# A change to a kernel

A Trainium2 kernel in raw Bass. Each change is traced through the code before it is run; then its result is given, and at the end why.

## The inputs

From the reference program:

~~~python
kernel_name = 'mk_gnn_preln_d1_gnn_r8_7d2c9c'
~~~

The reference program's inputs, by name, type and shape:

~~~text
x: float32 [6250, 128]
src: int32 [100000]
dst: int32 [100000]
edge_type_8: int32 [100000]
node_type_8: int32 [6250]
L0_gnn_Wk: float32 [2, 8, 128, 128]
L0_gnn_Wq: float32 [2, 8, 128, 128]
L0_gnn_Wv: float32 [2, 8, 128, 128]
L0_gnn_Wa: float32 [2, 8, 128, 128]
L0_gnn_pri: float32 [2, 8, 8]
L0_gnn_Watt: float32 [2, 8, 8, 16, 16]
L0_gnn_Wmsg: float32 [2, 8, 8, 16, 16]
L0_gnn_skip: float32 [2, 8]
L0_gnn_ln_g: float32 [2, 128]
L0_gnn_ln_b: float32 [2, 128]
L0_gnn_Wff: float32 [128, 128]
L0_gnn_bff: float32 [128]
~~~

## The kernel

This version passes the check below. Parts that the changes do not touch are left out, as marked.

~~~python
import concourse.bass as bass
from concourse import mybir
from contextlib import ExitStack
F32 = mybir.dt.float32
BF16 = mybir.dt.bfloat16
I32 = mybir.dt.int32
ALU = mybir.AluOpType
ACT = mybir.ActivationFunctionType
AX = mybir.AxisListType
P = 128
N = 6250
E = 100000
D = 128
H = 8
HS = D // H
TN = 8
R = 8
L = 2
NT = 50
NP = NT * P
G = 14
GH = G * H
B = 56
U = 4
T = B * G
EP = T * P
Q = 112
K7 = T // Q
W = K7 * P
NB = 16
BIG = 1e30
# ... lines 32 to 42 left out
def constants(nc, sb, sem):
    c = {}
    c["ident"] = sb("ident", [P, P])
    c["row"] = sb("row_iota", [P, P])
    c["before"] = sb("before", [P, P])
    c["ones"] = sb("ones", [P, P])
    c["tile_mask"] = sb("tile_mask", [GH, G])
    c["head_of_row"] = sb("head_of_row", [GH, H])
# ... lines 51 to 56 stand in the diff
        def _(pool):
# ... lines 58 to 64 stand in the diff
            g.affine_select(out=c["before"][:, :], in_=one[:, :], compare_op=ALU.is_ge, fill=0.0, base=-1,
                            pattern=[[1, P]], channel_multiplier=-1).then_inc(made, 1)
            g.affine_select(out=c["head_of_feature"][:, :], in_=one[0:H, :], compare_op=ALU.is_ge, fill=0.0,
# ... lines 68 to 81 stand in the diff
                                    c["ident"][0:GH, 0:GH].rearrange("p (g h) -> p h g", h=H),
                                    axis=AX.X, op=ALU.add).then_inc(copied, 1)
    return c
def edge_lists(nc, sem, dst, src, etype, edge_dst, edge_key, unsorted):
    full = E // W
    rest = E - full * W
    loaded, filled, keyed, stored, counted, summed = (sem(f"lists_{x}") for x in (
        "loaded", "filled", "keyed", "stored", "counted", "summed"))
    with ExitStack() as st:
        sb = lambda n, s, d=F32: st.enter_context(nc.sbuf_tensor(n, s, d))
# ... lines 92 to 94 left out
        ps = st.enter_context(nc.psum_tensor("l_ps", [1, 1], F32))
# ... lines 96 to 131 left out
def edge_sort(nc, c, sem, edge_dst, edge_key, unsorted, slots):
    s = Signals(sem, "sort")
    C1, C2 = 10, 6
    with ExitStack() as st:
        sb = lambda n, sh, d=F32: st.enter_context(nc.sbuf_tensor(f"s_{n}", sh, d))
        dst, key = sb("dst", [P, T], I32), sb("key", [P, T], I32)
        dstf, number = sb("dstf", [P, T]), sb("number", [P, T])
        after, diag, same = sb("after", [P, P]), sb("diag", [P, P]), sb("same", [P, P])
        zero, count, run = sb("zero", [P, NT]), sb("count", [P, NT]), sb("run", [P, NT])
        col, rank, total, held, place = (sb(n, [P, 1]) for n in ("col", "rank", "total", "held", "place"))
        idx, key_c, to, to1 = (sb(n, [P, 1], I32) for n in ("idx", "key_c", "to", "to1"))
        ps = st.enter_context(nc.psum_tensor("s_ps", [P, P], F32))
# ... lines 144 to 150 left out
        with nc.Block() as block:
# ... lines 152 to 168 left out
                    def then(ins, wait=True):
                        k[0] += 1
                        ins.then_inc(s["dv"], 1)
                        if wait:
                            dve.wait_ge(s["dv"], at + k[0])
# ... lines 174 to 178 left out
                    then(v.tensor_tensor(after[:, :], after[:, :], c["ident"][:, :], ALU.subtract))
# ... lines 180 to 186 left out
                        then(v.tensor_scalar(diag[:, :], c["ident"][:, :], col[:, 0:1], None, ALU.mult))
# ... lines 188 to 220 left out
                    nc.tensor.matmul(ps1[:, :], c["before"][:, :], run[:, NT - 1:NT], start=True, stop=True).then_inc(s["pe"], 1)
            @block.gpsimd
            def _(pool):
                g = nc.gpsimd
                at = lambda ap: bass.IndirectOffsetOnAxis(ap=ap[:, 0:1], axis=0)
                def ready():
                    pool.sem_inc(s["go"], 1)
                with where_unsorted(pool):
# ... lines 229 to 241 left out
                    with pool.Fori(0, T) as t:
# ... lines 243 to 247 left out
                        g.indirect_dma_start(out=edge_dst.rearrange("(e o) -> e o", o=1), out_offset=at(to1), in_=idx[:, :],
                                             in_offset=None).then_inc(s["put"], 16)
                        g.indirect_dma_start(out=edge_key.rearrange("(e o) -> e o", o=1), out_offset=at(to), in_=key_c[:, :],
                                             in_offset=None).then_inc(s["put"], 16)
                        pool.wait_ge(s["put"], (t * 2 + T + 2) * 16)
                        ready()
                    pool.wait_ge(s["put"], 16 * 3 * T)
                    ready()
def edge_tables(nc, c, sem, x, ntype, edge_dst, edge_key, tab, scratch):
    s = Signals(sem, "tables")
    with ExitStack() as st:
        sb = lambda n, sh, d=F32: st.enter_context(nc.sbuf_tensor(n, sh, d))
        cur, prev, key, lo_i, hi_i = (sb(f"e_{n}", [Q, W], I32) for n in ("cur", "prev", "key", "lo_i", "hi_i"))
        start, cid, rank, keyf, lo, hi = (sb(f"e_{n}", [Q, W]) for n in ("start", "cid", "rank", "keyf", "lo", "hi"))
        base, w0 = sb("e_base", [Q, 1]), sb("e_w0", [Q, K7])
        w0_i = sb("e_w0_i", [Q, K7], I32)
# ... lines 264 to 273 stand in the diff
        xr = sb("e_xr", [P, NT, XW])
        ps_t = [st.enter_context(nc.psum_tensor(f"e_ps_t{u}", [P, K7 + 1, P], F32)) for u in range(2)]
        ps_h = st.enter_context(nc.psum_tensor("e_ps_h", [P, NT], F32))
        ps_s = st.enter_context(nc.psum_tensor("e_ps_s", [P, 256], F32))
# ... lines 278 to 284 stand in the diff
                sp.dma_start(cur[:, :], edge_dst[1:EP + 1].rearrange("(p w) -> p w", w=W)).then_inc(s["loaded"], 16)
                sp.dma_start(prev[:, :], edge_dst[0:EP].rearrange("(p w) -> p w", w=W)).then_inc(s["loaded"], 16)
                sp.dma_start(key[:, :], edge_key.rearrange("(p w) -> p w", w=W)).then_inc(s["loaded"], 16)
# ... lines 288 to 294 left out
                w0_d = scratch["w0"].rearrange("(b s) -> b s", s=NB)
                with nc.allow_non_contiguous_dma(reason="a few words, once"):
                    sp.dma_start(w0_d[:, 0:K7], w0_i[0:Q:2, :]).then_inc(s["stored"], 16)
                    sp.dma_start(w0_d[:, K7:G], w0_i[1:Q:2, :]).then_inc(s["stored"], 16)
                    sp.dma_start(w0_d[:, G:NB], w0_i[0:Q:2, 0:NB - G]).then_inc(s["stored"], 16)
# ... lines 300 to 306 stand in the diff
                rank_d = scratch["rank"].rearrange("(b g o e) -> g o b e", g=G, e=P, o=1)
                for g in range(G):
                    sp.dma_start(lrb[g * H:(g + 1) * H, :, :], rank_d[g].to_broadcast([H, B, P])).then_inc(s["lrb_in"], 16)
                sp.wait_ge(s["rows_in"], 48)
            @block.vector
            def _(dve):
                v = nc.vector
                n = [0]
                def did(ins):
                    ins.then_inc(s["dv"], 1)
                    n[0] += 1
                def then(ins):
                    did(ins)
                    dve.wait_ge(s["dv"], n[0])
# ... lines 321 to 326 left out
                did(v.tensor_copy(hi[:, :], hi_i[:, :]))
                then(v.tensor_tensor_scan(cid[:, :], start[:, :], start[:, :], 0.0, ALU.add, ALU.max))
                dve.wait_ge(s["pe"], 1)
                then(v.tensor_scalar(cid[:, :], cid[:, :], ps_s[0:Q, 0:1], -1.0, ALU.add, ALU.add))
                c3 = cid[:, :].rearrange("p (k e) -> p k e", e=P)
                r3 = rank[:, :].rearrange("p (k e) -> p k e", e=P)
                s3 = start[:, :].rearrange("p (k e) -> p k e", e=P)
# ... lines 334 to 350 stand in the diff
                    v.tensor_tensor(hot_lo[u][:, :, :], row_b[:, :].rearrange("p (o e) -> p o e", o=1).to_broadcast([P, G, P]),
                                    lo_t[:, bass.ds(b * G, G)].rearrange("p (g o) -> p g o", o=1).to_broadcast([P, G, P]),
                                    ALU.is_equal).then_inc(s["hot"], 1)
                hots(0, 0, None)
                hots(1, 1, None)
                with dve.Fori(1, HALF) as i:
                    hots(i * 2, 0, i)
                    hots(i * 2 + 1, 1, i)
                dve.wait_ge(s["counted"], B + 1)
# ... lines 360 to 406 left out
            def _(act):
                def hots(b, u, i):
# ... lines 409 to 414 left out
                    nc.scalar.activation(hot_hi[u][:, :, :], off, ACT.Relu, bias=c["ones"][:, 0:1], scale=-1.0).then_inc(s["hot_hi"], 1)
                hots(0, 0, None)
                hots(1, 1, None)
                with act.Fori(1, HALF) as i:
# ... lines 419 to 421 left out
            def _(pool):
                g = nc.gpsimd
                g.memset(xr[:, :, :], 0.0).then_inc(s["filled"], 1)
# ... lines 425 to 430 stand in the diff
                        pool.wait_ge(s["hot_hi"], b - 1)
                    g.tensor_tensor(off_hi[u][:, :, :], row_b[:, 0:NT].rearrange("p (o e) -> p o e", o=1).to_broadcast([P, G, NT]),
                                    hi_t[:, bass.ds(b * G, G)].rearrange("p (g o) -> p g o", o=1).to_broadcast([P, G, NT]),
# ... lines 434 to 444 left out
def node_stage(nc, c, s, put_out, spent, l, tab, scratch, acc, weights, out):
    q_out, h_out = ([s[f"{x}_out{u}"] for u in range(2)] if l < L else None for x in "qh")
    first, last = l == 0, l == L
    PAIRS = NT // 2
    P2 = 2 * P
    HALF_R = R * 2 * HS
# ... lines 451 to 454 left out
    with ExitStack() as st:
        sb = lambda n, sh, d=F32: st.enter_context(nc.sbuf_tensor(f"n{l}_{n}", sh, d))
        pb = lambda n, sh: st.enter_context(nc.psum_tensor(f"n{l}_{n}", sh, F32))
# ... lines 458 to 474 left out
        ids = [sb(f"ids{u}", [P, 1], I32) for u in range(2)]
        ps_turn = pb("ps_turn", [P, 2, 256])
        if not last:
# ... lines 478 to 484 left out
            ps_kv, ps_q, ps_rel = pb("ps_kv", [P, 2, P2]), pb("ps_q", [P, 2, 256]), pb("ps_rel", [P, 4, 2, HALF_R])
# ... lines 486 to 490 left out
        def over(engine, step):
            start, stop = 1, PAIRS - 4
            for p in range(-LIN, start):
                step(p, p % 2, p // 2)
            with engine.Fori(0, (stop - start) // 2) as i:
                for n in range(2):
                    step(i * 2 + (start + n), (start + n) % 2, i + (start + n) // 2)
            for p in range(stop, PAIRS):
                step(p, p % 2, p // 2)
        def real(p):
            return not isinstance(p, int) or 0 <= p < PAIRS
        def early(p, n):
            return isinstance(p, int) and p < n
        def pair(a, p):
            return a[:, bass.ds(p * 2, 2), :]
# ... lines 506 to 514 left out
        with nc.Block() as block:
# ... lines 516 to 519 left out
                def did(ins):
                    ins.then_inc(s["dv"], 1)
                    n[0] += 1
                def then(ins):
                    did(ins)
                    dve.wait_ge(s["dv"], n[0])
# ... lines 526 to 572 left out
                    def then(ins, wait=True):
                        k[0] += 1
                        ins.then_inc(s["norm"], 1)
                        if wait:
                            dve.wait_ge(s["norm"], p * NORM + k[0])
# ... lines 578 to 660 left out
                    load(xr[:, :, :], tiles(scratch["rows"]), s["rows"])
# ... lines 662 to 728 left out
                def turned(p, u):
                    act.wait_ge(s["turn"], p + 1)
                    if not early(p, 2):
                        act.wait_ge(s["y_ps"], p * 2 - 2)
                    a.activation(ht[u][:, :, :], ps_turn[:, 0, :].rearrange("p (t n) -> p t n", t=2), ACT.Copy).then_inc(s["ht"], 1)
# ... lines 734 to 756 left out
            def _(pe):
# ... lines 758 to 771 left out
                def turn(p, u):
                    pe.wait_ge(s["norm"], (p + 1) * NORM)
                    if not early(p, 1):
                        pe.wait_ge(s["ht"], p)
                    for j in range(2):
                        ins = t_.transpose(ps_turn[:, 0, j * P:(j + 1) * P], final[u][:, j, :],
                                           c["ident"][:, :])
                    ins.then_inc(s["turn"], 1)
# ... lines 780 to 795 left out
                def related(p, j):
# ... lines 797 to 802 left out
                    for a in range(2):
                        for q in range(4):
                            rows = slice(q * 32, (q + 1) * 32)
                            ins = t_.matmul(ps_rel[:, q, a, :], kv_t[rows, a, j * P:(j + 1) * P],
# ... lines 807 to 839 left out
            def _(pool):
# ... lines 841 to 843 left out
                def put(i, u, peeled=False):
# ... lines 845 to 852 left out
                    pool.sem_inc(s["go"], 1)
                    if last:
                        g.indirect_dma_start(out=out[:, :], out_offset=bass.IndirectOffsetOnAxis(ap=ids[u][:, :], axis=0),
                                             in_=y[u][:, :], in_offset=None, bounds_check=N - 1, oob_is_err=False).then_inc(put_out[u], 16)
                    else:
                        g.indirect_dma_start(out=scratch["kv"].rearrange("(n r) d -> n (r d)", r=R),
                                             out_offset=bass.IndirectOffsetOnAxis(ap=ids[u][:, :], axis=0),
                                             in_=kv[u][:, :, :, :].rearrange("p r a d -> p (r a d)"), in_offset=None).then_inc(put_out[u], 16)
                put(0, 0, True)
                put(0, 1, True)
                with pool.Fori(1, NT // 2) as i:
                    for u in range(2):
                        put(i, u)
                for u in range(2):
# ... lines 867 to 885 stand in the diff
        carry = [sb(f"carry{u}", [H, G + 1]) for u in range(2)]
        into, top1, delta, grown = (sb(n, [H, G]) for n in ("into", "top1", "delta", "grown"))
# ... lines 888 to 894 stand in the diff
        for_dve, for_act = pb("ps_dve", [P, 512]), pb("ps_act", [P, 512])
        score_t, ends_ps, into_ps = for_dve[0:GH, 0:P], for_dve[0:H, 128:128 + 2 * G], for_dve[0:GH, 160:161]
        exp_ps, scale_ps = for_act[:, 0:GH], for_act[:, 128:128 + G]
        def over(engine, body, after, count=B):
            for j in range(U):
                body(0, j, j)
            with engine.Fori(1, count // U) as i:
                for j in range(U):
                    body(i, j, i * U + j)
            if after:
                after()
        def in_flight(i, j, b):
            whole = isinstance(b, int)
            return tuple(None if whole and not 0 <= b - n < B else (b - n, (j - n) % U) for n in range(3))
        def early(b, n):
            return isinstance(b, int) and b < n
        def windows(engine, regs, b, g):
# ... lines 912 to 922 stand in the diff
                        sp.wait_ge(s["spread"], (b - 1) * NF)
# ... lines 924 to 976 stand in the diff
                                 axis=AX.X).then_inc(s["score"], 1)
                def own_maxima(b):
                    dve.wait_ge(s["score_t"], b + 1)
                    dve.wait_ge(s["seam"], b + 1)
                    v.tensor_tensor_scan(fwd[:, :], seam[:, 0:P], score_t, -BIG, ALU.add, ALU.max).then_inc(s["chain"], 1)
                    dve.wait_ge(s["chain"], b * CHAIN + 1)
                    v.tensor_tensor_scan(top[:, ::-1], seam[:, 1:P + 1][:, ::-1], fwd[:, ::-1], -BIG, ALU.add, ALU.max).then_inc(s["chain"], 1)
                    dve.wait_ge(s["chain"], b * CHAIN + 2)
                    v.tensor_tensor(ends[:, :, :], c["tile_mask"][:, :].rearrange("p (o g) -> p o g", o=1).to_broadcast([GH, 2, G]),
# ... lines 986 to 993 stand in the diff
                    v.tensor_tensor_scan(ca[:, 1:G + 1], tab["pass"][:, bass.ds(b * G, G)], ends_ps[:, G:2 * G],
                                         cb[:, G:G + 1], ALU.add, ALU.max).then_inc(s["chain"], 1)
                    dve.wait_ge(s["chain"], b * CHAIN + 4)
                    v.tensor_tensor(into[:, :], ca[:, 0:G], tab["new"][:, bass.ds(b * G, G)], ALU.add).then_inc(s["chain"], 1)
                    dve.wait_ge(s["chain"], b * CHAIN + 5)
                    v.tensor_tensor(top1[:, :], into[:, :], ends_ps[:, 0:G], ALU.max).then_inc(s["chain"], 1)
                    v.tensor_tensor(into_x[:, :, :], into[:, :].rearrange("p (g o) -> p g o", o=1).to_broadcast([H, G, H]),
                                    c["ident"][0:H, 0:H].rearrange("p (o h) -> p o h", o=1).to_broadcast([H, G, H]),
                                    ALU.mult).then_inc(s["carry"], 1)
                    dve.wait_ge(s["chain"], b * CHAIN + 6)
                    v.tensor_tensor(delta[:, :], into[:, :], top1[:, :], ALU.subtract).then_inc(s["scale"], 1)
                def shift(b):
                    dve.wait_ge(s["carry_ps"], b + 1)
                    v.tensor_tensor_scan(m[:, :], seam[:, 0:P], top[:, :], into_ps, ALU.add, ALU.max).then_inc(s["chain"], 1)
                    dve.wait_ge(s["chain"], b * CHAIN + 7)
# ... lines 1009 to 1043 stand in the diff
                over(dve, step, end, B - U)
                dve.wait_ge(s["column"], T)
            @block.scalar
# ... lines 1047 to 1071 stand in the diff
                    a.activation(seam[:, :], tab["seam"][:, bass.ds(b, 1), :].rearrange("p o e -> p (o e)"),
# ... lines 1073 to 1104 stand in the diff
                over(act, step, end)
# ... lines 1106 to 1177 stand in the diff
                over(pe, step, end)
CHAIN = 7
def gnn(nc: bass.Bass, x, src, dst, edge_type_8, node_type_8, Wk, Wq, Wv, Wa, pri, Watt, Wmsg, skip, ln_g, ln_b,
        Wff, bff, out):
    weights = dict(Wk=Wk, Wq=Wq, Wv=Wv, Wa=Wa, pri=pri, Watt=Watt, Wmsg=Wmsg, skip=skip, ln_g=ln_g, ln_b=ln_b,
# ... lines 1183 to 1196 stand in the diff
        tab["pass"] = sb("tile_pass_sb", [H, T], BF16)
        unsorted = sb("unsorted", [1, 1], I32)
        edge_lists(nc, sem, dst, src, edge_type_8, edge_dst, edge_key, unsorted)
        edge_sort(nc, c, sem, edge_dst, edge_key, unsorted, dram("dst_slots", [NP, 1]))
        edge_tables(nc, c, sem, x, node_type_8, edge_dst, edge_key, tab, scratch)
        acc = sb("acc", [P, 2, NP])
# ... lines 1203 to 1224 left out
~~~

## The check

Each version is built for the chip and then run in the instruction-level simulator with its race detector on. The run must end, and the outputs must be finite and agree with the reference within bounds. A version can fail by a data race, a semaphore race, a deadlock, NaN or inf, wrong values, a read of memory that it has not written, or a refusal by the build. The simulator fills memory that was never written with NaN and refuses most reads of bytes that still belong to an earlier tile.

## Change 1, to the kernel above

~~~diff
--- before.py
+++ after.py
@@ -51,6 +51,7 @@
     c["head_of_feature"] = sb("head_of_feature", [H, D])
     c["type_iota"] = sb("type_iota", [P, TN])
     c["type_iota_i"] = sb("type_iota_i", [P, P], I32)
+    c["number_i"], c["number"] = sb("number_i", [P, 1], I32), sb("number", [P, 1])
     made, copied = sem("constants_made"), sem("constants_copied")
     with nc.Block() as block:
         @block.gpsimd
@@ -58,7 +59,8 @@
             g = nc.gpsimd
             g.memset(c["ones"][:, :], 1.0).then_inc(made, 1)
             g.iota(c["type_iota_i"][:, :], [[1, P]], base=0, channel_multiplier=0).then_inc(made, 1)
-            pool.wait_ge(made, 2)
+            g.iota(c["number_i"][:, :], [[0, 1]], base=0, channel_multiplier=1).then_inc(made, 1)
+            pool.wait_ge(made, 3)
             one = c["ones"]
             g.affine_select(out=c["ident"][:, :], in_=one[:, :], compare_op=ALU.is_equal, fill=0.0, base=0,
                             pattern=[[1, P]], channel_multiplier=-1).then_inc(made, 1)
@@ -68,14 +70,15 @@
                             base=0, pattern=[[1, D]], channel_multiplier=-HS).then_inc(made, 1)
             g.affine_select(out=c["tile_mask"][:, :], in_=one[0:GH, 0:G], compare_op=ALU.is_ge, fill=0.0,
                             base=0, pattern=[[-H, G]], channel_multiplier=1).then_inc(made, 1)
-            pool.wait_ge(made, 6)
+            pool.wait_ge(made, 7)
             g.affine_select(out=c["head_of_feature"][:, :], in_=c["head_of_feature"][:, :], compare_op=ALU.is_ge,
                             fill=0.0, base=HS - 1, pattern=[[-1, D]], channel_multiplier=HS).then_inc(made, 1)
             g.affine_select(out=c["tile_mask"][:, :], in_=c["tile_mask"][:, :], compare_op=ALU.is_ge,
                             fill=0.0, base=H - 1, pattern=[[H, G]], channel_multiplier=-1).then_inc(made, 1)
         @block.vector
         def _(dve):
-            dve.wait_ge(made, 8)
+            dve.wait_ge(made, 9)
+            nc.vector.tensor_copy(c["number"][:, :], c["number_i"][:, :]).then_inc(copied, 1)
             nc.vector.tensor_copy(c["row"][:, :], c["type_iota_i"][:, :]).then_inc(copied, 1)
             nc.vector.tensor_copy(c["type_iota"][:, :], c["type_iota_i"][:, 0:TN]).then_inc(copied, 1)
             nc.vector.tensor_reduce(c["head_of_row"][:, :],
@@ -264,10 +267,12 @@
         new_f, pas_f = sb("e_new", [Q, K7], BF16), sb("e_pas", [Q, K7], BF16)
         lo_t, hi_t = sb("e_lo_t", [P, T], BF16), sb("e_hi_t", [P, T], BF16)
         row_b = sb("e_row_b", [P, P], BF16)
+        rank_b = sb("e_rank_b", [Q, W], BF16)
         hot_lo = [sb(f"e_hot_lo{u}", [P, G, P], BF16) for u in range(2)]
         hot_hi = [sb(f"e_hot_hi{u}", [P, G, NT], BF16) for u in range(2)]
         off_hi = [sb(f"e_off_hi{u}", [P, G, NT], BF16) for u in range(2)]
         zero_b = sb("e_zero_b", [P, P], BF16)
+        zero_rank = sb("e_zero_rank", [P, G], BF16)
         has, pre, tot, run, num, cf = (sb(f"e_{n}", [P, NT]) for n in ("has", "pre", "tot", "run", "num", "cf"))
         nt_i, n_i, compact = sb("e_nt_i", [P, NT], I32), sb("e_n_i", [P, NT], I32), sb("e_compact", [P, NT], I32)
         lrb = sb("e_lrb", [GH, B, P])
@@ -278,7 +283,7 @@
         full = N // P
         rest = N - full * P
         HALF = B // 2
-        tiles_of = lambda a: a[:, :].rearrange("p (q k) -> p k q", k=K7)
+        tiles_of = lambda a: a.rearrange("p (q k) -> p k q", k=K7)
         with nc.Block() as block:
             @block.sync
             def _(sp):
@@ -300,7 +305,11 @@
                 sp.dma_start(scratch["rank"].rearrange("(p w) -> p w", w=W), rank[:, :]).then_inc(s["stored"], 16)
                 sp.dma_start(scratch["new"].rearrange("(p w) -> p w", w=K7), new_f[:, :]).then_inc(s["stored"], 16)
                 sp.dma_start(scratch["pas"].rearrange("(p w) -> p w", w=K7), pas_f[:, :]).then_inc(s["stored"], 16)
-                sp.wait_ge(s["stored"], 96)
+                sp.wait_ge(s["rank16"], 1)
+                sp.wait_ge(s["pads"], 2)
+                sp.dma_start(scratch["rank16"][0:EP].rearrange("(p w) -> p w", w=W), rank_b[:, :]).then_inc(s["stored"], 16)
+                sp.dma_start(scratch["rank16"][EP:EP + G * P].rearrange("(p w) -> p w", w=G), zero_rank[:, :]).then_inc(s["stored"], 16)
+                sp.wait_ge(s["stored"], 128)
                 sp.dma_start(tab["w0"][:, :], scratch["w0"].rearrange("(p w) -> p w", p=1)).then_inc(s["rows_in"], 16)
                 for to, of in ((tab["new"], scratch["new"]), (tab["pass"], scratch["pas"])):
                     sp.dma_start(to[:, :], of.rearrange("(p w) -> p w", p=1).to_broadcast([H, T])).then_inc(s["rows_in"], 16)
@@ -334,17 +343,18 @@
                 did(v.tensor_copy(w0_i[:, :], c3[:, :, 0]))
                 then(v.tensor_tensor(r3, c3, c3[:, :, 0:1].to_broadcast([Q, K7, P]), ALU.subtract))
                 then(v.tensor_scalar(new_f[:, :], s3[:, :, 0], -BIG, None, ALU.mult))
+                v.tensor_copy(rank_b[:, :], rank[:, :]).then_inc(s["rank16"], 1)
                 did(v.scalar_tensor_tensor(out=pas_f[:, :], in0=r3[:, :, P - 1], scalar=-BIG, in1=new_f[:, :],
                                            op0=ALU.mult, op1=ALU.add))
                 then(v.tensor_copy(row_b[:, :], c["row"][:, :]))
                 dve.wait_ge(s["pe"], 2)
-                did(v.tensor_copy(tiles_of(tab["rank"]), ps_t[0][:, 0:K7, 0:Q]))
+                did(v.tensor_copy(tiles_of(tab["rank"][:, :]), ps_t[0][:, 0:K7, 0:Q]))
                 dve.wait_ge(s["pe"], 3)
-                did(v.tensor_copy(tiles_of(tab["key"]), ps_t[1][:, 0:K7, 0:Q]))
+                did(v.tensor_copy(tiles_of(tab["key"][:, 0:T]), ps_t[1][:, 0:K7, 0:Q]))
                 dve.wait_ge(s["pe"], 4)
-                did(v.tensor_copy(tiles_of(lo_t), ps_t[0][:, 0:K7, 0:Q]))
+                did(v.tensor_copy(tiles_of(lo_t[:, :]), ps_t[0][:, 0:K7, 0:Q]))
                 dve.wait_ge(s["pe"], 5)
-                then(v.tensor_copy(tiles_of(hi_t), ps_t[1][:, 0:K7, 0:Q]))
+                then(v.tensor_copy(tiles_of(hi_t[:, :]), ps_t[1][:, 0:K7, 0:Q]))
                 def hots(b, u, i):
                     if i is not None:
                         dve.wait_ge(s["counted"], b - 1)
@@ -425,6 +435,8 @@
                 g.memset(nt_i[:, :], 0).then_inc(s["filled"], 1)
                 g.memset(zero_b[:, :], 0.0).then_inc(s["filled"], 1)
                 g.iota(n_i[:, :], [[P, NT]], base=0, channel_multiplier=1).then_inc(s["filled"], 1)
+                g.memset(zero_rank[:, :], 0.0).then_inc(s["pads"], 1)
+                g.memset(tab["key"][:, T:T + U * G], 0).then_inc(s["pads"], 1)
                 pool.wait_ge(s["dv"], 17)
                 def offsets(b, u, i):
                     if i is not None:
@@ -867,19 +879,22 @@
                     pool.wait_ge(put_out[u], 8 * NT)
 def edge_stage(nc, c, s, rows_in, spent, l, tab, scratch, acc):
     q_in = [s[f"q_in{u}"] for u in range(2)]
+    ranks_in = [s[f"ranks_in{u}"] for u in range(2)]
     TP = G // 2
     EARLY = 8
     FOUR = 4
     NF = -(-G // FOUR)
+    AHEAD = 2 * U
     fours = [range(FOUR * k, min(G, FOUR * (k + 1))) for k in range(NF)]
     with ExitStack() as st:
         sb = lambda n, sh, d=F32: st.enter_context(nc.sbuf_tensor(f"g{l}_{n}", sh, d))
         pb = lambda n, sh: st.enter_context(nc.psum_tensor(f"g{l}_{n}", sh, F32))
-        ids = [sb(f"ids{j}", [P, G], I32) for j in range(U)]
+        ids = [sb(f"ids{u}", [P, U * G], I32) for u in range(2)]
         rows = [sb(f"rows{j}", [P, G, 2 * D]) for j in range(U)]
         qw = [sb(f"qw{u}", [P, G, D]) for u in range(2)]
+        rank_row = [sb(f"rank_row{u}", [P, G * P], BF16) for u in range(2)]
+        hot_t = [sb(f"hot_t{u}", [P, G, P]) for u in range(2)]
         hot = [sb(f"hot{j}", [P, G, P]) for j in range(U)]
-        hot_t = sb("hot_t", [P, G, P])
         score = sb("score", [P, G, H])
         fwd, top, m, shifted, exp_t = (sb(n, [GH, P]) for n in ("fwd", "top", "m", "shifted", "exp_t"))
         ends = sb("ends", [GH, 2, G])
@@ -888,7 +903,6 @@
         into_x = sb("into_x", [H, G, H])
         seam = sb("seam", [GH, P + 1], BF16)
         scale = [sb(f"scale{u}", [P, G]) for u in range(2)]
-        firsts = [sb(f"firsts{u}", [P, G, 2]) for u in range(2)]
         ps_q = [pb(f"ps_q{u}", [P, FOUR, D]) for u in range(2)]
         ps_hot = [pb(f"ps_hot{u}", [P, FOUR, P]) for u in range(2)]
         ps_sum = [pb(f"ps_sum{u}", [P, 2, 2, P]) for u in range(2)]
@@ -912,11 +926,16 @@
             if g % 4 == 0:
                 engine.reg_load(regs, tab["w0"][0:1, bass.ds(b * NB + g, 4)])
             return engine.snap(regs[g % 4], min_val=0, max_val=N)
+        def pair(k):
+            return range(2 * k, 2 * k + 2)
         with nc.Block() as block:
             @block.sync
             def _(sp):
                 spent.clear(sp)
                 regs = [sp.alloc_register(f"sp_window{l}_{k}") for k in range(4)]
+                rank_d = scratch["rank16"].rearrange("(b o w) -> b o w", o=1, w=G * P)
+                def ranks(b, u):
+                    sp.dma_start(rank_row[u][:, :], rank_d[bass.ds(b, 1), :, :].rearrange("b o w -> (b o) w").to_broadcast([P, G * P])).then_inc(ranks_in[u], 16)
                 def batch(i, j, b):
                     u = j % 2
                     if not early(b, 2):
@@ -924,53 +943,64 @@
                     for g in range(G):
                         w = windows(sp, regs, b, g)
                         sp.dma_start(qw[u][:, g, :], scratch["q"][bass.ds(w, P), :]).then_inc(q_in[u], 16)
+                    if not early(b, 1):
+                        sp.wait_ge(s["hot_t"], b)
+                    ranks(b + 1, 1 - u)
+                ranks(0, 0)
                 over(sp, batch, None)
             @block.gpsimd
             def _(pool):
                 g_ = nc.gpsimd
-                def batch(i, j, b):
-                    if not early(b, U):
-                        pool.wait_ge(s["sums"], (b - U + 1) * TP)
-                    g_.tensor_copy(ids[j][:, :], tab["key"][:, bass.ds(b * G, G)]).then_inc(s["ids"], 1)
-                    pool.wait_ge(s["ids"], b + 1)
-                    pool.sem_inc(s["go"], 1)
+                def number(first, u):
+                    g_.tensor_copy(ids[u][:, :], tab["key"][:, bass.ds(first * G, U * G)]).then_inc(s["ids"], 1)
+                def batch(b, j, half, turn):
                     for g in range(G):
+                        if g % FOUR == 0 and not early(b, U):
+                            pool.wait_ge(s["sums"], (b - U) * TP + min(TP, g // 2 + 2))
+                            pool.sem_inc(s["go"], 1)
+                        if g == EARLY and j == U - 1:
+                            number(b + 1, 1 - half)
+                        if g == 0 and j == 0:
+                            pool.wait_ge(s["ids"], turn + 1)
+                            pool.sem_inc(s["go"], 1)
                         g_.indirect_dma_start(out=rows[j][:, g, :], out_offset=None, in_=scratch["kv"][:, :],
-                                              in_offset=bass.IndirectOffsetOnAxis(ap=ids[j][:, g:g + 1], axis=0)).then_inc(rows_in[2 * j + (g >= EARLY)], 16)
-                    if isinstance(b, int) and b == 0:
-                        g_.memset(acc[:, :, :], 0.0).then_inc(s["zeroed"], 1)
-                        for u in range(2):
-                            g_.memset(carry[u][:, :], -BIG).then_inc(s["zeroed"], 1)
-                over(pool, batch, None)
+                                              in_offset=bass.IndirectOffsetOnAxis(ap=ids[half][:, j * G + g:j * G + g + 1], axis=0)).then_inc(rows_in[2 * j + (g >= EARLY)], 16)
+                def eight(first, turn):
+                    for n in range(AHEAD):
+                        batch(first + n, n % U, n // U, turn + n // U)
+                number(0, 0)
+                eight(0, 0)
+                with pool.Fori(1, B // AHEAD) as i:
+                    eight(i * AHEAD, i * 2)
             @block.vector
             def _(dve):
                 v = nc.vector
                 regs = [dve.alloc_register(f"dve_window{l}_{k}") for k in range(4)]
-                def one_hot(b, j):
-                    if not early(b, U):
-                        dve.wait_ge(s["sums"], (b - U + 1) * TP)
-                    v.tensor_tensor(hot[j][:, :, :], c["row"][:, :].rearrange("p (o e) -> p o e", o=1).to_broadcast([P, G, P]),
-                                    tab["rank"][:, bass.ds(b * G, G)].rearrange("p (g o) -> p g o", o=1).to_broadcast([P, G, P]),
-                                    ALU.is_equal).then_inc(s["hot"], 1)
-                def columns(b, j, some):
-                    dve.wait_ge(s["copied"], b * G + some[-1] + 1)
-                    for g in some:
-                        w = windows(dve, regs, b, g)
+                def one_hot(b, u, turn):
+                    dve.wait_ge(ranks_in[u], turn * 16)
+                    if not early(b, 2):
+                        dve.wait_ge(s["spread"], (b - 1) * NF)
+                        dve.wait_ge(s["turned_ps"], (b - 1) * NF)
+                    v.tensor_scalar(hot_t[u][:, :, :].rearrange("p g e -> p (g e)"), rank_row[u][:, :], c["number"][:, 0:1], None,
+                                    ALU.is_equal).then_inc(s["hot_t"], 1)
+                def columns(b, j, k):
+                    at_node = [windows(dve, regs, b, g) for g in pair(k)]
+                    dve.wait_ge(s["copied"], b * G + 2 * k + 2)
+                    for g, w in zip(pair(k), at_node):
                         if not (early(b, 1) and g == 0):
                             dve.wait_ge(s["column"], b * G + g)
                         at = acc[:, :, bass.ds(w, 1)]
-                        v.scalar_tensor_tensor(out=at, in0=at, scalar=scale[j % 2][:, g:g + 1], in1=firsts[j % 2][:, g, :].rearrange("p (a o) -> p a o", o=1),
+                        v.scalar_tensor_tensor(out=at, in0=at, scalar=scale[j % 2][:, g:g + 1], in1=ps_sum[(j * TP + k) % 2][:, g % 2, :, 0:1],
                                                op0=ALU.mult, op1=ALU.add).then_inc(s["column"], 1)
-                def products(i, j, b, some):
-                    for k in some:
-                        four = fours[k]
-                        if k == 0:
-                            dve.wait_ge(rows_in[2 * j], (i + 1) * 16 * EARLY)
-                        if k * FOUR == EARLY:
-                            dve.wait_ge(rows_in[2 * j + 1], (i + 1) * 16 * (G - EARLY))
-                        part = rows[j][:, four[0]:four[-1] + 1, 0:D]
-                        dve.wait_ge(s["spread"], b * NF + k + 1)
-                        v.tensor_tensor(part, part, ps_q[k % 2][:, 0:len(four), :], ALU.mult).then_inc(s["prod"], 1)
+                def products(i, j, b, k):
+                    four = fours[k]
+                    if k == 0:
+                        dve.wait_ge(rows_in[2 * j], (i + 1) * 16 * EARLY)
+                    if k * FOUR == EARLY:
+                        dve.wait_ge(rows_in[2 * j + 1], (i + 1) * 16 * (G - EARLY))
+                    part = rows[j][:, four[0]:four[-1] + 1, 0:D]
+                    dve.wait_ge(s["spread"], b * NF + k + 1)
+                    v.tensor_tensor(part, part, ps_q[k % 2][:, 0:len(four), :], ALU.mult).then_inc(s["prod"], 1)
                 def scores(j, b):
                     dve.wait_ge(s["prod"], b * NF + NF)
                     v.reduce_sum(score[:, :, :], rows[j][:, :, 0:D].rearrange("p g (h d) -> p g h d", h=H),
@@ -986,8 +1016,6 @@
                                     top[:, 0:P:P - 1].rearrange("p (a o) -> p a o", o=1).to_broadcast([GH, 2, G]),
                                     ALU.mult).then_inc(s["ends"], 1)
                 def carried(b, j):
-                    if early(b, 1):
-                        dve.wait_ge(s["zeroed"], 3)
                     dve.wait_ge(s["ends_ps"], b + 1)
                     ca, cb = carry[j % 2], carry[1 - j % 2]
                     v.tensor_copy(ca[:, 0:1], cb[:, G:G + 1]).then_inc(s["chain"], 1)
@@ -1009,35 +1037,51 @@
                     v.tensor_tensor(shifted[:, :], score_t, m[:, :], ALU.subtract).then_inc(s["shifted"], 1)
                 def messages(b, j):
                     dve.wait_ge(s["exp_sb"], b + 1)
-                    v.tensor_tensor(rows[j][:, :, D:2 * D], rows[j][:, :, D:2 * D], rows[j][:, :, 0:D], ALU.mult).then_inc(s["message"], 1)
+                    part = rows[j][:, :, D:2 * D].rearrange("p g (h d) -> p g h d", h=H)
+                    v.tensor_tensor(part, part, exp_ps.rearrange("p (g h o) -> p g h o", h=H, o=1).to_broadcast([P, G, H, HS]),
+                                    ALU.mult).then_inc(s["message"], 1)
                 def step(i, j, b):
                     new, mid, old = in_flight(i, j, b)
                     if mid:
                         own_maxima(mid[0])
-                    if new:
-                        products(i, j, b, [0])
+                    if old:
+                        columns(*old, 0)
+                    if new:
+                        products(i, j, b, 0)
                     if mid:
                         carried(*mid)
+                    if old:
+                        columns(*old, 1)
                     if new and in_flight(i, j + 1, b + 1)[0]:
-                        one_hot(b + 1, (j + 1) % U)
+                        one_hot(b + 1, (j + 1) % 2, i * 2 + (j + 1) // 2 + 1)
                     if mid:
                         shift(mid[0])
-                    if new:
-                        products(i, j, b, [1])
-                    if old:
-                        columns(*old, range(0, 4))
-                    if new:
-                        products(i, j, b, [2])
-                    if old:
-                        columns(*old, range(4, 8))
-                    if new:
-                        products(i, j, b, [3])
+                    if old:
+                        columns(*old, 2)
+                    if new:
+                        products(i, j, b, 1)
+                    if old:
+                        columns(*old, 3)
+                    if new:
+                        products(i, j, b, 2)
+                    if old:
+                        columns(*old, 4)
+                    if new:
+                        products(i, j, b, 3)
+                    if old:
+                        columns(*old, 5)
+                    if new:
                         scores(j, b)
                     if mid:
                         messages(*mid)
                     if old:
-                        columns(*old, range(8, G))
-                one_hot(0, 0)
+                        columns(*old, 6)
+                v.memset(acc[:, 0, :], 0.0).then_inc(s["zeroed"], 1)
+                v.memset(acc[:, 1, :], 0.0).then_inc(s["zeroed"], 1)
+                for u in range(2):
+                    v.memset(carry[u][:, :], -BIG).then_inc(s["zeroed"], 1)
+                one_hot(0, 0, 1)
+                dve.wait_ge(s["zeroed"], 4)
                 def end():
                     for n in range(U + 2):
                         step(B // U - 1, n, B - U + n)
@@ -1047,25 +1091,21 @@
             def _(act):
                 a = nc.scalar
                 regs = [act.alloc_register(f"act_window{l}_{k}") for k in range(4)]
-                def copies(b, j, some):
-                    for g in some:
+                def copies(b, j, k):
+                    for g in pair(k):
                         w = windows(act, regs, b, g)
-                        ps = ps_sum[(j * TP + g // 2) % 2]
                         if g % 2 == 0:
-                            act.wait_ge(s["sums"], b * TP + g // 2 + 1)
-                            a.activation(firsts[j % 2][:, g:g + 2, :].rearrange("p g (a o) -> p g a o", o=1),
-                                         ps[:, :, :, 0:1], ACT.Copy)
+                            act.wait_ge(s["sums"], b * TP + k + 1)
                         if early(b, 1) and g == 0:
-                            act.wait_ge(s["zeroed"], 3)
+                            act.wait_ge(s["zeroed"], 4)
                         else:
                             act.wait_ge(s["copied"], b * G + g)
-                        a.activation(acc[:, :, bass.ds(w + 1, P - 1)], ps[:, g % 2, :, 1:P],
+                        a.activation(acc[:, :, bass.ds(w + 1, P - 1)], ps_sum[(j * TP + k) % 2][:, g % 2, :, 1:P],
                                      ACT.Copy).then_inc(s["copied"], 1)
-                def turned(b, some):
-                    for k in some:
-                        four = fours[k]
-                        act.wait_ge(s["turned_ps"], b * NF + k + 1)
-                        a.activation(hot_t[:, four[0]:four[-1] + 1, :], ps_hot[k % 2][:, 0:len(four), :], ACT.Copy).then_inc(s["turned"], 1)
+                def turned(b, j, k):
+                    four = fours[k]
+                    act.wait_ge(s["turned_ps"], b * NF + k + 1)
+                    a.activation(hot[j][:, four[0]:four[-1] + 1, :], ps_hot[k % 2][:, 0:len(four), :], ACT.Copy).then_inc(s["turned"], 1)
                 def flags(b):
                     if not early(b, 1):
                         act.wait_ge(s["chain"], b * CHAIN)
@@ -1073,32 +1113,41 @@
                                  ACT.Copy).then_inc(s["seam"], 1)
                 def step(i, j, b):
                     new, mid, old = in_flight(i, j, b)
-                    if new:
-                        turned(b, range(0, 3))
-                    if old:
-                        copies(*old, range(0, 4))
+                    if old:
+                        copies(*old, 0)
+                    if new:
+                        turned(b, j, 0)
+                    if old:
+                        copies(*old, 1)
                     if mid:
                         act.wait_ge(s["scale"], mid[0] + 1)
                         a.activation(grown[:, :], delta[:, :], ACT.Exp).then_inc(s["scale_sb"], 1)
-                    if new:
-                        turned(b, [3])
-                    if old:
-                        copies(*old, range(4, 8))
+                    if old:
+                        copies(*old, 2)
                     if mid:
                         act.wait_ge(s["scale_ps"], mid[0] + 1)
                         a.activation(scale[mid[1] % 2][:, :], scale_ps, ACT.Copy).then_inc(s["scale_sb"], 1)
                         act.wait_ge(s["shifted"], mid[0] + 1)
                         a.activation(exp_t[:, :], shifted[:, :], ACT.Exp).then_inc(s["exp_t"], 1)
-                    if old:
-                        copies(*old, range(8, 10))
+                    if new:
+                        turned(b, j, 1)
+                    if old:
+                        copies(*old, 3)
                     if mid:
                         act.wait_ge(s["exp_ps"], mid[0] + 1)
                         a.activation(rows[mid[1]][:, :, 0:D].rearrange("p g (h d) -> p g h d", h=H),
                                      exp_ps.rearrange("p (g h o) -> p g h o", h=H, o=1).to_broadcast([P, G, H, HS]), ACT.Copy).then_inc(s["exp_sb"], 1)
                     if old:
-                        copies(*old, range(10, G))
+                        copies(*old, 4)
+                    if new:
+                        turned(b, j, 2)
+                        turned(b, j, 3)
+                    if old:
+                        copies(*old, 5)
                     if new:
                         flags(b)
+                    if old:
+                        copies(*old, 6)
                 def end():
                     for n in range(2):
                         step(B // U, n, B + n)
@@ -1106,72 +1155,75 @@
             @block.tensor
             def _(pe):
                 t = nc.tensor
-                def sums(b, j, some):
-                    for g in some:
-                        if g == 0:
-                            pe.wait_ge(s["message"], b + 1)
-                        if g % 2 == 0 and not (early(b, 1) and g < 4):
-                            pe.wait_ge(s["copied"], b * G + g - 2)
-                        ps = ps_sum[(j * TP + g // 2) % 2]
+                def sums(b, j, k):
+                    if k == 0:
+                        pe.wait_ge(s["message"], b + 1)
+                        pe.wait_ge(s["turned"], (b + 1) * NF)
+                    if not (early(b, 1) and k < 2):
+                        pe.wait_ge(s["column"], b * G + 2 * k - 2)
+                    ps = ps_sum[(j * TP + k) % 2]
+                    for g in pair(k):
                         t.matmul(ps[:, g % 2, 0, :], rows[j][:, g, D:2 * D], hot[j][:, g, :], start=True, stop=True)
                         ins = t.matmul(ps[:, g % 2, 1, :], rows[j][:, g, 0:D], hot[j][:, g, :], start=True, stop=True)
-                        if g % 2:
-                            ins.then_inc(s["sums"], 1)
-                def turn(b, j, some):
-                    for k in some:
-                        if k == 0:
-                            pe.wait_ge(s["hot"], b + 1)
-                        if not (early(b, 1) and k < 2):
-                            pe.wait_ge(s["turned"], b * NF + k - 1)
-                        for n, g in enumerate(fours[k]):
-                            ins = t.transpose(ps_hot[k % 2][:, n, :], hot[j][:, g, :], c["ident"][:, :])
-                        ins.then_inc(s["turned_ps"], 1)
-                def spread(i, j, b, some):
-                    for k in some:
-                        if k == 0:
-                            pe.wait_ge(q_in[j % 2], (i * 2 + j // 2 + 1) * 16 * G)
-                        pe.wait_ge(s["turned"], b * NF + k + 1)
-                        if not (early(b, 1) and k < 2):
-                            pe.wait_ge(s["prod"], b * NF + k - 1)
-                        for n, g in enumerate(fours[k]):
-                            ins = t.matmul(ps_q[k % 2][:, n, :], hot_t[:, g, :], qw[j % 2][:, g, :], start=True, stop=True)
-                        ins.then_inc(s["spread"], 1)
+                    ins.then_inc(s["sums"], 1)
+                def turn(b, j, k):
+                    if not (early(b, 1) and k < 2):
+                        pe.wait_ge(s["turned"], b * NF + k - 1)
+                    for n, g in enumerate(fours[k]):
+                        ins = t.transpose(ps_hot[k % 2][:, n, :], hot_t[j % 2][:, g, :], c["ident"][:, :])
+                    ins.then_inc(s["turned_ps"], 1)
+                def spread(i, j, b, k):
+                    if k == 0:
+                        pe.wait_ge(q_in[j % 2], (i * 2 + j // 2 + 1) * 16 * G)
+                        pe.wait_ge(s["hot_t"], b + 1)
+                    if not (early(b, 1) and k < 2):
+                        pe.wait_ge(s["prod"], b * NF + k - 1)
+                    for n, g in enumerate(fours[k]):
+                        ins = t.matmul(ps_q[k % 2][:, n, :], hot_t[j % 2][:, g, :], qw[j % 2][:, g, :], start=True, stop=True)
+                    ins.then_inc(s["spread"], 1)
                 def step(i, j, b):
                     new, mid, old = in_flight(i, j, b)
-                    if new:
-                        turn(b, j, [0, 1])
                     if mid:
                         pe.wait_ge(s["score"], mid[0] + 1)
                         t.transpose(score_t, score[:, :, :].rearrange("p g h -> p (g h)"), c["ident"][:, :]).then_inc(s["score_t"], 1)
                     if new:
-                        spread(i, j, b, [0])
-                        turn(b, j, [2])
-                    if old:
-                        sums(*old, range(0, 4))
+                        spread(i, j, b, 0)
+                    if old:
+                        sums(*old, 0)
+                    if new:
+                        turn(b, j, 0)
                     if mid:
                         pe.wait_ge(s["ends"], mid[0] + 1)
                         t.matmul(ends_ps, c["head_of_row"][:, :], ends[:, :, :].rearrange("p a g -> p (a g)"), start=True, stop=True).then_inc(s["ends_ps"], 1)
-                    if new:
-                        turn(b, j, [3])
-                        spread(i, j, b, [1])
-                    if old:
-                        sums(*old, range(4, 8))
+                    if old:
+                        sums(*old, 1)
+                    if new:
+                        spread(i, j, b, 1)
                     if mid:
                         pe.wait_ge(s["carry"], mid[0] + 1)
                         t.matmul(into_ps, into_x[:, :, :].rearrange("p g h -> p (g h)"), c["ones"][0:H, 0:1], start=True, stop=True).then_inc(s["carry_ps"], 1)
                         pe.wait_ge(s["scale_sb"], mid[0] * 2 + 1)
                         t.matmul(scale_ps, c["head_of_feature"][:, :], grown[:, :], start=True, stop=True).then_inc(s["scale_ps"], 1)
-                    if new:
-                        spread(i, j, b, [2])
-                    if old:
-                        sums(*old, range(8, 10))
-                    if new:
-                        spread(i, j, b, [3])
+                    if old:
+                        sums(*old, 2)
+                    if new:
+                        turn(b, j, 1)
+                        spread(i, j, b, 2)
+                    if old:
+                        sums(*old, 3)
                     if mid:
                         pe.wait_ge(s["exp_t"], mid[0] + 1)
                         t.transpose(exp_ps, exp_t[:, :], c["ident"][0:GH, 0:GH]).then_inc(s["exp_ps"], 1)
-                    if old:
-                        sums(*old, range(10, G))
+                    if new:
+                        turn(b, j, 2)
+                        spread(i, j, b, 3)
+                    if old:
+                        sums(*old, 4)
+                    if new:
+                        turn(b, j, 3)
+                    if old:
+                        sums(*old, 5)
+                        sums(*old, 6)
                 def end():
                     for n in range(2):
                         step(B // U, n, B + n)
@@ -1183,14 +1235,14 @@
                    Wff=Wff, bff=bff)
     dram = lambda n, sh, d=F32: nc.dram_tensor(n, sh, d, kind="Internal").ap()
     edge_dst, edge_key = dram("edge_dst", [EP + 1], I32), dram("edge_key", [EP], I32)
-    scratch = dict(w0=dram("window_starts", [B * NB], I32), rank=dram("edge_rank", [EP]), new=dram("tile_new", [T], BF16),
+    scratch = dict(w0=dram("window_starts", [B * NB], I32), rank=dram("edge_rank", [EP]), rank16=dram("edge_rank16", [EP + G * P], BF16), new=dram("tile_new", [T], BF16),
                    pas=dram("tile_pass", [T], BF16), type=dram("node_type_row", [NP], BF16), rows=dram("node_rows", [NP, XW]), h=dram("node_h", [NP, D]),
                    q=dram("node_q", [NP, D]), kv=dram("node_kv", [NP * R, 2 * D]))
     with ExitStack() as st:
         sb = lambda n, s, d=F32: st.enter_context(nc.sbuf_tensor(n, s, d))
         sem = lambda n: st.enter_context(nc.semaphore(n))
         c = constants(nc, sb, sem)
-        tab = dict(key=sb("edge_key_sb", [P, T], I32), rank=sb("edge_rank_sb", [P, T]),
+        tab = dict(key=sb("edge_key_sb", [P, T + U * G], I32), rank=sb("edge_rank_sb", [P, T]),
                    seam=sb("seam_flags", [GH, B, P + 1], BF16),
                    w0=sb("window_starts_sb", [1, B * NB], I32), new=sb("tile_new_sb", [H, T], BF16),
                    id=sb("node_id", [P, NT], I32), type=sb("node_type", [P, NT, TN]))
~~~

### Trace

1. The diff, in order.
- `constants`: new `number_i`, `number`; counts on `made` become 3, 7, 9.
- `edge_tables`: new `rank_b`, `zero_rank`, DRAM `rank16`, semaphores `rank16` and `pads`; `stored` becomes 128; `tab["key"]` grows by `U * G` = 56 columns.
- `edge_stage` buffers: `ids` becomes two of 56 columns; `hot_t` doubles; `rank_row` is new; `firsts` goes.
- SP: `ranks(b + 1, 1 - u)` with semaphores `ranks_in`.
- Pool: gathers by groups of eight batches; the memsets leave.
- DVE: `one_hot` builds `hot_t`; `columns` reads `ps_sum`; `messages` reads `exp_ps`; memsets arrive.
- ACT: `turned` writes `hot[j]`; `copies` goes pair by pair.
- PE: `sums`, `turn`, `spread` are reordered.

2. Constants. A memset and two iotas give 3. Four `affine_select`s give 7, and two more give 9. `number` holds the partition index, copied after `made` reaches 9. The counts agree.

3. `edge_tables`. `rank_b` is copied after the `then` that writes `rank`, and `sp.wait_ge(s["rank16"], 1)` covers it. Two Pool memsets give `pads` 2 with no wait in front of them. `stored` gets three w0 DMAs (48), rank, new and pas (96), and two more: 128. `rank16` has EP + 1792 elements. `zero_rank` is 128 by 14 = 1792, so the pad is fully written. `dv` does not count the `rank_b` copy, so `dve.wait_ge` and the Pool's 17 keep their meaning. Ranks below 128 are exact in bf16.

4. SBUF in `edge_stage`, bytes per partition: acc 51200, rows 57344, qw 14336, `rank_row` 7168, `hot_t` 14336, hot 28672, ids 448, score 448, five [GH, P] tiles 2560, other small ones about 1300. That is about 177800. The tables add 29464 (key 3360, rank 3136, seam 14448, w0 3584, new and pass 3136, type and id 1800), and constants about 3200. About 210500 against about 208 KiB by the Trainium skill's SBUF page, so the printed tensors fit with about 2 KiB spare. Allocations in left-out lines are not counted.

5. Does a gather overwrite rows still in use? For b = 4 and g = 0, 4, 8, 12 the waits on `sums` are 2, 4, 6, 7 pairs of batch 0, covering tiles 0–3, 4–7, 8–11, 12–13. `number(b + 1, 1 - half)` at b = 7, g = 8 rewrites `ids[0]`, used by batches 0 to 3. `sums` of batch 3 at 6 pairs follows `message`, which follows both `rows_in` waits, so those gathers have landed. At b = 55, `number(56, 0)` reads key columns 784 to 839, written under `pads`.

6. Can two engines meet in a `ps_sum` bank? Each is 2·2·128·4 = 2048 bytes, one bank. `columns(b, j, k)` waits `copied` at `b * G + 2 * k + 2`, after both ACT reads. PE waits `column` at `b * G + 2 * k - 2`, the pair two back. At k = 0 that is pair 5 of the previous batch, and bank parity continues because TP = 7, also at j = 3 to 0 (27, then 0). The three engines take turns.

7. `exp_ps` and `scale_ps` share a bank. DVE reads `exp_ps` after `exp_sb`, when ACT has finished reading. The next PE write there follows `sums(*old, 0)`, which waits `message`. Closed. DVE takes one PSUM tensor input in each of the two new forms, which is legal.

8. `hot_t`: `one_hot(b)` waits `spread` and `turned_ps` at (b − 1)·4, so batch b − 2 is read out. `hot[j]` is rewritten by ACT after `copies(*old, 0)`, whose `sums` of b − 2 follow those of b − 4. `scale` is rewritten after a copy whose `sums` pair waited for earlier columns. All closed. The transposed orientation also fits: `hot_t` is node by edge, so `spread` uses it as lhsT, and `hot` is edge by node for `sums`.

9. Deadlock in step s? PE `sums` pair 2 needs columns pair 0; pair 3 needs pair 1, issued before `shift`; pair 4 needs pair 2; pair 5 needs pair 3, which needs ACT's copies 3, after `turned` 1. `turn` 3 needs `turned` 1, issued before copies 3. `spread` 3 needs products 1. Pair 6 needs pair 4, after products 2 on `spread` 2. ACT's `exp_sb` needs `exp_ps`, which PE issues before `turn` 2. No cycle. `zeroed` is 4 from two acc and two carry memsets.

10. `ranks_in` counts. `ranks(0, 0)` gives the first 16 on u = 0; `one_hot(1)` waits 16 on u = 1; `one_hot(4)` waits 48 on u = 0 (batches 0, 2, 4). `ranks(b + 1)` waits `hot_t` at b, so the old row has been read. The last wait on u = 0 is `one_hot(54)`: turn 28, value 448.

11. What of the last issue? In b = 55, u = 1, SP issues `ranks(56, 0)`: a write of the pad row into `rank_row[0]`, raising `ranks_in[0]` to 464. In `step`, DVE calls `one_hot` only while `in_flight(i, j + 1, b + 1)[0]` holds, so no `one_hot(56)` runs. `over(sp, batch, None)` has no trailing wait. No printed line waits for 464.

12. Does anything else order it? `rank_row` leaves scope when the ExitStack closes, and a later stage takes its bytes. `put` in `node_stage` ends with `pool.wait_ge(put_out[u], 8 * NT)`, an explicit wait for its own DMAs. The Trainium skill's DMA page says the completion semaphore is the ordering available to an author; the same queue does not order two DMAs. An engine barrier at block end would order engine instructions, not this transfer. The semaphore clear by `spent.clear(sp)` is exposed as well; how it treats a pending increment lies in left-out lines.

13. Forecast. Pipeline, banks and counts close. The exposed access is the 57th rank load into `rank_row[0]`, whose landing nothing printed awaits before the space is reused. In time it would land long before, so values would be right, but a detector that works on ordering would report a data race, with a semaphore race on `ranks_in[0]` second. Unseen closing lines could still cover it.

Verdict before the run: it fails with a data race (chance of passing: 45 in 100).

### Result

The version failed with a data race.

~~~text
RaceCondition: Single-core race (core 0)
WRITE(n1_bd0) without proper synchronization with prior op WRITE(g0_rank_row0) that updates edges_ranks_in0 to 464, but this WRITE only waited on edges_ranks_in0 >= 448. The prior op is SDMA packets on HWDGE queue of SP (qSPDynamicHW) engines 0,1,2,3,4,5,6,7,8,9,10,11,12,13,14,15 (#962 on engine 0).
Prior Instruction I-3058 :  SP DMACopy out=[dt.bfloat16@g0_rank_row0_set:[[1792, 128], [1, 1792]], R64[SP_bcreg0_lo:SP_bcreg0_hi]] in=[dt.bfloat16@edge_rank16_set:R[SP_tmp_3056][[0, 128], [1, 1792]], R64[SP_bcreg0_lo:SP_bcreg0_hi]] queue=qSPDynamicHW mode=Copy oob_is_err=True cce_op=AluOpType.bypass single_packet=False ant_dge_precooked=True  update:S[edges_ranks_in0]+=16
Current Instruction I-8843 : DVE Memset out=[dt.float32@n1_bd0_set:[[256, 128], [1, 256]]] mode=Const constant=0  update:S[nodes_built]++1
~~~

## Trying a fix

Steps 11 and 12 found this: prior I-3058 is `ranks(56, 0)`, raising `edges_ranks_in0` to 464; current I-8843, the `n1_bd0` memset, inherits only `one_hot(54)`'s 448. The closing `number(56, 0)` likewise raises `ids` to 15 while waits stop at 14. `ranks_in[0]` needs a closing wait; the patch gives `ids` one too.

~~~diff
--- before.py
+++ after.py
@@ -973,4 +973,5 @@
                 with pool.Fori(1, B // AHEAD) as i:
                     eight(i * AHEAD, i * 2)
+                pool.wait_ge(s["ids"], B // U + 1)
             @block.vector
             def _(dve):
@@ -1087,4 +1088,5 @@
                         step(B // U - 1, n, B - U + n)
                 over(dve, step, end, B - U)
+                dve.wait_ge(ranks_in[0], (B // 2 + 1) * 16)
                 dve.wait_ge(s["column"], T)
             @block.scalar
~~~

SP issues 29 loads on u = 0, so DVE's wait for 464 is met and orders `rank_row[0]` before its bytes pass to `n1_bd0`. Pool's 15 counts one first copy and 14 in the batches. Neither wait holds back work that its increment needs, so no deadlock follows. The semaphore clear is then ordered too. Left-out lines or a race in a later stage, hidden by this early stop, remain the risk. Chance of passing: 84 in 100.

The patched version passed the check.

The run confirms that DVE's wait for 464 removes the reported race; it was a simulator run, not one on a chip. That wait cures the fault and gives up no part of the change, only the freedom of DVE's program to end before the unread load lands. The Pool's wait for 15 was not tested alone: no message named `ids`, so the need of a closing wait is shown for `ranks_in[0]` alone. That the semaphore clear "is then ordered too" rests on left-out lines, namely on what stands between these waits and the clear.

## Why change 1 failed

The deciding rule is on the Trainium skill's DMA page: the completion semaphore is the ordering a kernel author has, and only the full increment means that all the data has landed. Before the change `edge_stage` had no rank load. The last loads of SP's loop went to `qw`, and `spread` waits on `q_in` for all of them.

On a chip the same order is missing, and a pad write so late that it lands after the weights are loaded into `n1_bd0` could corrupt it; a whole pipeline tail lies between, so damage is possible but unlikely (not run).

The trace in hindsight. Steps 10 to 12 decided it: the last waited value, the last increment, and reuse of the bytes by a later stage.

Step 12 misplaces one line: `pool.wait_ge(put_out[u], 8 * NT)` is not in `put`, but stands after the calls of it, at the end of the Pool's program.

Step 4's sum left out unprinted allocations, but both the failing and the patched version were built, so space is settled. Step 12's view of a barrier at block end rested on unseen code; the report shows that whatever stands there did not cover this DMA. Step 13's second fault, a semaphore race on `ranks_in[0]`, was not reported; the patched version awaits that increment. The closures in steps 5 to 9 are supported by the patched version's pass, in the simulator only.

To carry over. When a loop gains a DMA that prefetches for the next trip, compare the last value its semaphore reaches with the last value anyone waits for, and find who reuses the destination after the final, unread load.
